# LSTM input projection moved from fp32 matmuls to split fp16 hi/lo matmuls for time groups 3 to 15, with the activation split done on GpSimd

A Trainium2 kernel in raw Bass, reviewed for correctness before it was run.

## The reference

~~~python
import numpy as np
import jax
import jax.numpy as jnp
def _softmax(x, axis=-1):
    return jax.nn.softmax(x, axis=axis)
def _gelu(x):
    return jax.nn.gelu(x, approximate=True)
def _silu(x):
    return jax.nn.silu(x)
def _sigmoid(x):
    return jax.nn.sigmoid(x)
def _layernorm(x, axis=-1, eps=1e-05):
    m = jnp.mean(x, axis=axis, keepdims=True)
    v = jnp.var(x, axis=axis, keepdims=True)
    return (x - m) / jnp.sqrt(v + eps)
def _scatter_add(tgt, idx, src, axis=0):
    return tgt.at[idx].add(src)
def _segment_sum(src, seg, n):
    return jax.ops.segment_sum(src, seg, n)
kernel_name = 'mk_adaln_attn_ffn_d1_seqx_r8_36679a'
def setup_inputs(seed: int=0):
    np.random.seed(seed)
    _w = jnp.asarray
    def _rec_inputs():
        import jax
        import jax.numpy as jnp
        _rk = jax.random.key(seed)
        x = -0.000125 + 0.9999 * jax.random.normal(jax.random.fold_in(_rk, 1), (16, 128, 128), jnp.float32)
        _lenS = 128 - jax.random.randint(jax.random.fold_in(_rk, 7), (16,), 0, max(1, 128 // 4) + 1, jnp.int32)
        _lenS2 = 128 - jax.random.randint(jax.random.fold_in(_rk, 8), (16,), 0, max(1, 128 // 4) + 1, jnp.int32)
        cond_1024 = -0.00493535 + 1.00056 * jax.random.normal(jax.random.fold_in(_rk, 11), (16, 128), jnp.float32)
        return (x, cond_1024)
    x, cond_1024 = _rec_inputs()
    def _L0_cond_setup():
        import jax, jax.numpy as jnp
        import numpy as np
        import math
        N, T, D, H = (64, 64, 128, 128)
        key = jax.random.key(seed)
        k1, k2, k3, k4 = jax.random.split(key, 4)
        x = jax.random.normal(k1, (N, T, D), dtype=jnp.float32)
        h0 = jax.random.normal(k2, (N, H), dtype=jnp.float32)
        Wx = jax.random.normal(k3, (D, 4 * H), dtype=jnp.float32) / math.sqrt(D)
        Wh = jax.random.normal(k4, (H, 4 * H), dtype=jnp.float32) / math.sqrt(H)
        b = jnp.zeros((4 * H,), dtype=jnp.float32)
        return {'x': x, 'h0': h0, 'Wx': Wx, 'Wh': Wh, 'b': b}
    _L0_cond_all = _L0_cond_setup()
    _L0_cond_in = {k: v for k, v in _L0_cond_all.items() if k in ('Wx', 'Wh', 'b')}
    del _L0_cond_all
    def _L0_attn_setup():
        import jax, jax.numpy as jnp
        import numpy as np
        B, L, D = (2, 256, 128)
        H, HD = (16, 64)
        LD = 32
        key = jax.random.key(seed)
        ks = jax.random.split(key, 6)
        s = lambda fan_in: 1.0 / np.sqrt(fan_in)
        x_bld = jax.random.normal(ks[0], (B, L, D), dtype=jnp.float32)
        Wq = jax.random.normal(ks[1], (D, H, HD), dtype=jnp.float32) * s(D)
        Wkv_down = jax.random.normal(ks[2], (D, LD), dtype=jnp.float32) * s(D)
        Wk_up = jax.random.normal(ks[3], (LD, H, HD), dtype=jnp.float32) * s(LD)
        Wv_up = jax.random.normal(ks[4], (LD, H, HD), dtype=jnp.float32) * s(LD)
        Wout = jax.random.normal(ks[5], (H, HD, D), dtype=jnp.float32) * s(H * HD)
        return {'x_bld': x_bld, 'Wq': Wq, 'Wkv_down': Wkv_down, 'Wk_up': Wk_up, 'Wv_up': Wv_up, 'Wout': Wout}
    _L0_attn_all = _L0_attn_setup()
    _L0_attn_in = {k: v for k, v in _L0_attn_all.items() if k in ('Wq', 'Wkv_down', 'Wk_up', 'Wv_up', 'Wout')}
    del _L0_attn_all
    def _L0_cond2_setup():
        import jax, jax.numpy as jnp
        import numpy as np
        INPUT_DIM = 128
        HIDDEN_DIM = 128
        CHUNK_SIZE = 4
        def _linear_params(key, fan_in, fan_out):
            kw, kb = jax.random.split(key)
            bound = 1.0 / np.sqrt(fan_in)
            W = jax.random.uniform(kw, (fan_in, fan_out), jnp.float32, -bound, bound)
            b = jax.random.uniform(kb, (fan_out,), jnp.float32, -bound, bound)
            return (W, b)
        def _gru_forward(x, h0, Wz, bz, Wr, br, Wh, bh, Wp, bp):
            B, T, D = x.shape
            t = jnp.arange(T)
            do_prop = ((t + 1) % CHUNK_SIZE == 0) & (t < T - 1)
            xs = jnp.transpose(x, (1, 0, 2))
            def step(h, inp):
                x_t, prop = inp
                comb = jnp.concatenate([x_t, h], axis=-1)
                z = jax.nn.sigmoid(comb @ Wz + bz)
                r = jax.nn.sigmoid(comb @ Wr + br)
                comb2 = jnp.concatenate([x_t, r * h], axis=-1)
                h_cand = jnp.tanh(comb2 @ Wh + bh)
                h_new = (1.0 - z) * h + z * h_cand
                h_next = jnp.where(prop, jnp.tanh(h_new @ Wp + bp), h_new)
                return (h_next, h_new)
            _, ys = jax.lax.scan(step, h0, (xs, do_prop))
            return jnp.transpose(ys, (1, 0, 2))
        key = jax.random.key(seed)
        ks = jax.random.split(key, 6)
        x = jax.random.normal(ks[0], (64, 64, INPUT_DIM), jnp.float32)
        h0 = jax.random.normal(ks[1], (64, HIDDEN_DIM), jnp.float32)
        Wz, bz = _linear_params(ks[2], INPUT_DIM + HIDDEN_DIM, HIDDEN_DIM)
        Wr, br = _linear_params(ks[3], INPUT_DIM + HIDDEN_DIM, HIDDEN_DIM)
        Wh, bh = _linear_params(ks[4], INPUT_DIM + HIDDEN_DIM, HIDDEN_DIM)
        Wp, bp = _linear_params(ks[5], HIDDEN_DIM, HIDDEN_DIM)
        return {'x': x, 'h0': h0, 'Wz': Wz, 'bz': bz, 'Wr': Wr, 'br': br, 'Wh': Wh, 'bh': bh, 'Wp': Wp, 'bp': bp}
    _L0_cond2_all = _L0_cond2_setup()
    _L0_cond2_in = {k: v for k, v in _L0_cond2_all.items() if k in ('Wz', 'bz', 'Wr', 'br', 'Wh', 'bh', 'Wp', 'bp')}
    del _L0_cond2_all
    def _L0_ffn_setup():
        import jax, jax.numpy as jnp
        import numpy as np
        EMBED_DIM = 128
        HIDDEN_DIM = 512
        NUM_EXPERTS = 8
        TOP_K = 2
        key = jax.random.key(seed)
        k_x, k_g, k_w1, k_w2 = jax.random.split(key, 4)
        x = jax.random.normal(k_x, (2, 64, EMBED_DIM), dtype=jnp.float32)
        gate_w = jax.random.normal(k_g, (NUM_EXPERTS, EMBED_DIM), dtype=jnp.float32) * (1.0 / np.sqrt(EMBED_DIM))
        w1 = jax.random.normal(k_w1, (NUM_EXPERTS, EMBED_DIM, HIDDEN_DIM), dtype=jnp.float32) * np.sqrt(2.0 / EMBED_DIM)
        b1 = jnp.zeros((NUM_EXPERTS, HIDDEN_DIM), dtype=jnp.float32)
        w2 = jax.random.normal(k_w2, (NUM_EXPERTS, HIDDEN_DIM, EMBED_DIM), dtype=jnp.float32) * np.sqrt(2.0 / HIDDEN_DIM)
        b2 = jnp.zeros((NUM_EXPERTS, EMBED_DIM), dtype=jnp.float32)
        return {'x': x, 'gate_w': gate_w, 'w1': w1, 'b1': b1, 'w2': w2, 'b2': b2}
    _L0_ffn_all = _L0_ffn_setup()
    _L0_ffn_in = {k: v for k, v in _L0_ffn_all.items() if k in ('gate_w', 'w1', 'b1', 'w2', 'b2')}
    del _L0_ffn_all
    return {'x': x, 'cond_1024': cond_1024, 'L0_cond_Wx': _L0_cond_in['Wx'], 'L0_cond_Wh': _L0_cond_in['Wh'], 'L0_cond_b': _L0_cond_in['b'], 'L0_attn_Wq': _L0_attn_in['Wq'], 'L0_attn_Wkv_down': _L0_attn_in['Wkv_down'], 'L0_attn_Wk_up': _L0_attn_in['Wk_up'], 'L0_attn_Wv_up': _L0_attn_in['Wv_up'], 'L0_attn_Wout': _L0_attn_in['Wout'], 'L0_cond2_Wz': _L0_cond2_in['Wz'], 'L0_cond2_bz': _L0_cond2_in['bz'], 'L0_cond2_Wr': _L0_cond2_in['Wr'], 'L0_cond2_br': _L0_cond2_in['br'], 'L0_cond2_Wh': _L0_cond2_in['Wh'], 'L0_cond2_bh': _L0_cond2_in['bh'], 'L0_cond2_Wp': _L0_cond2_in['Wp'], 'L0_cond2_bp': _L0_cond2_in['bp'], 'L0_ffn_gate_w': _L0_ffn_in['gate_w'], 'L0_ffn_w1': _L0_ffn_in['w1'], 'L0_ffn_b1': _L0_ffn_in['b1'], 'L0_ffn_w2': _L0_ffn_in['w2'], 'L0_ffn_b2': _L0_ffn_in['b2']}
def reference(x, cond_1024, L0_cond_Wx, L0_cond_Wh, L0_cond_b, L0_attn_Wq, L0_attn_Wkv_down, L0_attn_Wk_up, L0_attn_Wv_up, L0_attn_Wout, L0_cond2_Wz, L0_cond2_bz, L0_cond2_Wr, L0_cond2_br, L0_cond2_Wh, L0_cond2_bh, L0_cond2_Wp, L0_cond2_bp, L0_ffn_gate_w, L0_ffn_w1, L0_ffn_b1, L0_ffn_w2, L0_ffn_b2):
    import jax
    import jax.numpy as jnp
    def _L0_cond_ref(x, h0, Wx, Wh, b):
        import jax, jax.numpy as jnp
        import numpy as np
        import math
        N, T, D, H = (64, 64, 128, 128)
        Hdim = h0.shape[1]
        c0 = jnp.zeros_like(h0)
        xW = jnp.einsum('ntd,dk->tnk', x, Wx) + b
        def step(carry, xw_t):
            prev_h, prev_c = carry
            a = xw_t + prev_h @ Wh
            i = jax.nn.sigmoid(a[:, :Hdim])
            f = jax.nn.sigmoid(a[:, Hdim:2 * Hdim])
            o = jax.nn.sigmoid(a[:, 2 * Hdim:3 * Hdim])
            g = jnp.tanh(a[:, 3 * Hdim:])
            next_c = f * prev_c + i * g
            next_h = o * jnp.tanh(next_c)
            return ((next_h, next_c), next_h)
        _, hs = jax.lax.scan(step, (h0, c0), xW)
        return jnp.transpose(hs, (1, 0, 2))
    def _L0_attn_ref(x_bld, Wq, Wkv_down, Wk_up, Wv_up, Wout):
        import jax, jax.numpy as jnp
        import numpy as np
        B, L, D = (2, 256, 128)
        H, HD = (16, 64)
        LD = 32
        q_blhd = jnp.einsum('bld,dhk->blhk', x_bld, Wq)
        latent_bll = jnp.einsum('bld,dc->blc', x_bld, Wkv_down)
        k_blhd = jnp.einsum('blc,chk->blhk', latent_bll, Wk_up)
        v_blhd = jnp.einsum('blc,chk->blhk', latent_bll, Wv_up)
        attn = jnp.einsum('bqhd,bkhd->bhqk', q_blhd, k_blhd) / jnp.sqrt(jnp.asarray(HD, dtype=x_bld.dtype))
        l = x_bld.shape[1]
        mask = (jnp.arange(l)[None, :] <= jnp.arange(l)[:, None])[None, None]
        neg_inf = jnp.finfo(attn.dtype).min
        attn = jax.nn.softmax(jnp.where(mask, attn, neg_inf), axis=-1)
        y_blhd = jnp.einsum('bhqk,bkhd->bqhd', attn, v_blhd)
        return jnp.einsum('bqhd,hdo->bqo', y_blhd, Wout)
    def _L0_cond2_ref(x, h0, Wz, bz, Wr, br, Wh, bh, Wp, bp):
        import jax, jax.numpy as jnp
        import numpy as np
        INPUT_DIM = 128
        HIDDEN_DIM = 128
        CHUNK_SIZE = 4
        def _linear_params(key, fan_in, fan_out):
            kw, kb = jax.random.split(key)
            bound = 1.0 / np.sqrt(fan_in)
            W = jax.random.uniform(kw, (fan_in, fan_out), jnp.float32, -bound, bound)
            b = jax.random.uniform(kb, (fan_out,), jnp.float32, -bound, bound)
            return (W, b)
        def _gru_forward(x, h0, Wz, bz, Wr, br, Wh, bh, Wp, bp):
            B, T, D = x.shape
            t = jnp.arange(T)
            do_prop = ((t + 1) % CHUNK_SIZE == 0) & (t < T - 1)
            xs = jnp.transpose(x, (1, 0, 2))
            def step(h, inp):
                x_t, prop = inp
                comb = jnp.concatenate([x_t, h], axis=-1)
                z = jax.nn.sigmoid(comb @ Wz + bz)
                r = jax.nn.sigmoid(comb @ Wr + br)
                comb2 = jnp.concatenate([x_t, r * h], axis=-1)
                h_cand = jnp.tanh(comb2 @ Wh + bh)
                h_new = (1.0 - z) * h + z * h_cand
                h_next = jnp.where(prop, jnp.tanh(h_new @ Wp + bp), h_new)
                return (h_next, h_new)
            _, ys = jax.lax.scan(step, h0, (xs, do_prop))
            return jnp.transpose(ys, (1, 0, 2))
        return _gru_forward(x, h0, Wz, bz, Wr, br, Wh, bh, Wp, bp)
    def _L0_ffn_ref(x, gate_w, w1, b1, w2, b2):
        import jax, jax.numpy as jnp
        import numpy as np
        EMBED_DIM = 128
        HIDDEN_DIM = 512
        NUM_EXPERTS = 8
        TOP_K = 2
        orig_shape = x.shape
        xt = x.reshape(-1, EMBED_DIM)
        logits = xt @ gate_w.T
        probs = jax.nn.softmax(logits, axis=-1)
        top_w, top_i = jax.lax.top_k(probs, TOP_K)
        top_w = top_w / (top_w.sum(axis=-1, keepdims=True) + 1e-09)
        h = jnp.einsum('td,ndh->tnh', xt, w1) + b1
        h = jax.nn.gelu(h, approximate=False)
        out_all = jnp.einsum('tnh,nhd->tnd', h, w2) + b2
        sel = jnp.take_along_axis(out_all, top_i[:, :, None], axis=1)
        out = (sel * top_w[:, :, None]).sum(axis=1)
        return out.reshape(orig_shape)
    x = x + _L0_attn_ref(_L0_cond_ref(x, cond_1024, L0_cond_Wx, L0_cond_Wh, L0_cond_b), L0_attn_Wq, L0_attn_Wkv_down, L0_attn_Wk_up, L0_attn_Wv_up, L0_attn_Wout)
    x = x + _L0_ffn_ref(_L0_cond2_ref(x, cond_1024, L0_cond2_Wz, L0_cond2_bz, L0_cond2_Wr, L0_cond2_br, L0_cond2_Wh, L0_cond2_bh, L0_cond2_Wp, L0_cond2_bp), L0_ffn_gate_w, L0_ffn_w1, L0_ffn_b1, L0_ffn_w2, L0_ffn_b2)
    return x
_drawn_inputs = setup_inputs
def setup_inputs(seed=0):
    import zlib
    import numpy as np
    out = dict(_drawn_inputs(seed))
    spreads = {'L0_cond_b': (0.0, 0.1), 'L0_ffn_b1': (0.0, 0.1), 'L0_ffn_b2': (0.0, 0.1)}
    factors = {'L0_attn_Wq': 7.77, 'L0_attn_Wk_up': 6.464, 'L0_cond2_bz': 3.005, 'L0_cond2_br': 20.435}
    for name, (base, spread) in spreads.items():
        noise = np.random.default_rng([zlib.crc32(name.encode()), seed]).standard_normal(out[name].shape)
        drawn = base * np.exp(spread * noise) if base else spread * noise
        out[name] = jnp.asarray(drawn.astype(out[name].dtype))
    for name, factor in factors.items():
        out[name] = (out[name] * factor).astype(out[name].dtype)
    return out
~~~

## The kernel before

This version passed the check below.

Parts that the change does not touch are left out, as marked.

~~~python
import numpy as np
import concourse.bass as bass
from concourse import mybir
from contextlib import ExitStack
B, T, D = 16, 128, 128
H, HD, LD = 16, 64, 32
E, F = 8, 512
GS = 8
TOK = GS * B
NG = T // GS
TB = 8
NBLK = T // TB
HQ = 4
HG = H // HQ
NU = B // 4
FC = F // 128
NEG = -1.0e30
SH = 256.0
SW = 256.0
SP = SH * SW
W1_STEP = (17, 18, 19, 20, 21, 22, 23, 25)
LAG = 18
LAST = T + LAG
O_S, O_T, O_V, O_P = 2, 4, 5, 9
WARM_END = 30
FOLDS = (3, 4, 5, 6)
NHID = 8
STEPS = LAST + 8
TILES = [[0]] + [[2 * m - 1, 2 * m] for m in range(1, 7)] + [[13], [14], [15]]
NVIS = len(TILES)
UPS_ONE = (0, 0, 1, 1, 2, 2, 3, 3)
UPS_TWO = (30, 31, 32, 33, 38, 39, 40, 41)
FIRST_UP = {0: 30, 7: LAST - 8, 8: LAST - 4, 9: LAST}
DOWNS_TWO = ((34, "A", 0, 0), (34, "B", 0, 1), (35, "A", 1, 0), (35, "B", 1, 1), (36, "A", 2, 0), (36, "B", 2, 1),
             (37, "B", 3, 0), (38, "B", 3, 1), (42, "A", 4, 0), (42, "B", 4, 1), (43, "A", 5, 0), (43, "B", 5, 1),
             (44, "A", 6, 0), (44, "B", 6, 1), (45, "B", 7, 0), (46, "B", 7, 1))
DOWNS_FIRST = ((34, "A"), (34, "B"), (35, "A"), (35, "B"), (36, "A"), (36, "B"), (37, "B"), (38, "B"))
# ... lines 38 to 75 left out
ROUTES, FIRST, SOFT, PICK, GATES = ({route_stages(i)[n]: i for i in range(NG)} for n in range(5))
UPS = up_tasks()
UP_NO, GELUS = {}, {}
# ... lines 79 to 82 left out
DOWN_AT = down_groups()
ORDER = {}
# ... lines 85 to 96 left out
TO_GELU = [k for k, half in UPS if half == 0 and (k - 1, 0) not in UPS]
TO_EXP = [TB + O_S] + [k + 2 for k, half in UPS if half == 0 and (k + 1, 0) not in UPS and k < T]
# ... lines 99 to 102 left out
def build(nc, a, out):
    f32 = mybir.dt.float32
    f16 = mybir.dt.float16
    bf16 = mybir.dt.bfloat16
    ALU = mybir.AluOpType
    ACT = mybir.ActivationFunctionType
    AX = mybir.AxisListType
    ctx = ExitStack()
    with ctx:
        def sb(name, shape, dt=f32):
            return ctx.enter_context(nc.sbuf_tensor(name, shape, dt))
        def pb(name, shape, dt=f32):
            return ctx.enter_context(nc.psum_tensor(name, shape, dt))
        def sem(name):
            return ctx.enter_context(nc.semaphore(name))
        ident = sb("ident", [128, 128])
        ident16 = sb("ident16", [128, 128], bf16)
        ind32 = sb("ind32", [128, 512])
        ind = sb("ind", [128, 512], bf16)
        gscale = sb("gscale", [128, 2])
        mask32 = sb("mask32", [128, TB])
        cmask = sb("cmask", [128, 4, TB], bf16)
        bias = sb("bias", [128, 2, 128])
        biasP = sb("biasP", [128, 2, 128], bf16)
        b1 = sb("b1", [128, E, FC])
        b2 = sb("b2", [128, E * D])
        b2P = sb("b2P", [128, E * D], bf16)
        onesP = sb("onesP", [128, 128], bf16)
        still = sb("still", [128, 512], bf16)
        lWx = sb("lWx", [128, 4, 128])
        lWh = sb("lWh", [128, 4, 128])
        lWhi = sb("lWhi", [128, 4, 128], f16)
        lWlo = sb("lWlo", [128, 4, 128], f16)
        Wkvd = sb("Wkvd", [128, HQ, LD])
        Wqkhi = sb("Wqkhi", [128, H * LD], f16)
        Wqklo = sb("Wqklo", [128, H * LD], f16)
        Wkvdhi = sb("Wkvdhi", [128, HQ * LD], f16)
        Wkvdlo = sb("Wkvdlo", [128, HQ * LD], f16)
        Wvo = sb("Wvo", [128, HG, D])
        gWx = sb("gWx", [128, 3, 128])
        gWh = sb("gWh", [128, 3, 128])
        gW1 = sb("gW1", [128, 3, 128])
        gW2 = sb("gW2", [128, 3, 128])
        gWhi = sb("gWhi", [128, 2, 128], f16)
        gWlo = sb("gWlo", [128, 2, 128], f16)
        gWp = sb("gWp", [128, 128])
        gateW = sb("gateW", [128, E])
        tri = sb("tri", [128, E, E])
        w1 = sb("w1", [128, E, F])
        w1hi = sb("w1hi", [128, E, F], f16)
        w1lo = sb("w1lo", [128, E, F], f16)
        w2 = sb("w2", [128, E, FC, D])
        xT = sb("xT", [128, T * B])
        x1T = sb("x1T", [128, T * B])
        h0T = sb("h0T", [128, B])
        hhi = sb("hhi", [128, T + 1, B], f16)
        hlo = sb("hlo", [128, T + 1, B], f16)
        g8 = sb("g8", [128, T + 2, B])
# ... lines 161 to 181 left out
        P = sb("P", [128, 2, 4, 128])
# ... lines 183 to 186 left out
        OT = sb("OT", [128, 2, NU, 4, 32])
# ... lines 188 to 242 left out
        set_ones = sem("set_ones")
        set_b2lo = sem("set_b2lo")
        set_w1hi = sem("set_w1hi")
        set_w1 = sem("set_w1")
        l_gates = sem("l_gates")
        l_tanh = sem("l_tanh")
        l_mul = sem("l_mul")
        l_c = sem("l_c")
        l_tc = sem("l_tc")
        l_hi = sem("l_hi")
        l_h = sem("l_h")
        l_lo = sem("l_lo")
        g_rz = sem("g_rz")
        g_tanh = sem("g_tanh")
        g_rh = sem("g_rh")
        g_a = sem("g_a")
        g_cand = sem("g_cand")
        g_c = sem("g_c")
        g_b = sem("g_b")
        g_hi = sem("g_hi")
        g_h = sem("g_h")
        g_lo = sem("g_lo")
        g_prop = sem("g_prop")
        g_p = sem("g_p")
        lat_mm = sem("lat_mm")
        lat_done = sem("lat_done")
        lat_split = sem("lat_split")
        latn_done = sem("latn_done")
        q_mm = sem("q_mm")
        q_hi = sem("q_hi")
        q_lo = sem("q_lo")
        qbd_done = [sem(f"qbd_done{n}") for n in range(2)]
        s_mm = sem("s_mm")
        mx_done = sem("mx_done")
        exp_done = sem("exp_done")
        pt_mm = sem("pt_mm")
        pt_done = sem("pt_done")
        pt_split = sem("pt_split")
        o_mm = sem("o_mm")
        rs_done = sem("rs_done")
        on_done = sem("on_done")
        ot_done = sem("ot_done")
        proj_mm = sem("proj_mm")
        x1_done = sem("x1_done")
        r_mm = sem("r_mm")
        r_copy = sem("r_copy")
        r_th = sem("r_th")
        r_cmp = sem("r_cmp")
        r_rank = sem("r_rank")
        r_ranked = sem("r_ranked")
        route = [sem(f"route{n}") for n in range(2)]
        up_mm = sem("up_mm")
        gelu = sem("gelu")
        down_mm = sem("down_mm")
        acc_done = sem("acc_done")
# ... lines 298 to 301 left out
        GATE = (slice(0, 3), slice(3, 4))
        HALVES = (0.5, 1.0)
        NCLEAR = 12
        PARTS = (0, 64, 96)
        def S_of(L, n):
            return (pS if n % 2 else pH[0])[:, :].rearrange("p (j t) -> p j t", j=4)[:, :, 0:L]
        V_ = pV[:, 0:256].rearrange("p (j c) -> p j c", j=4)
# ... lines 309 to 315 left out
        def _(sp):
            sp.dma_start(whole(lWh), a["lWh"]).then_inc(loaded_w, 16)
            sp.dma_start(whole(lWx), a["lWx"]).then_inc(loaded_lx, 16)
            sp.wait_ge(cleared, 2)
            for q in PARTS:
# ... lines 321 to 346 left out
            def store(i):
                m, tg = visit_of(i)
                sp.wait_ge(acc_done, ORDER[(m, E - 1, tg)] + 1)
                row = (2 + i) * TOK
                sp.dma_start(out[row:row + TOK, :], acc[:, m % 3, tg, :]).then_inc(stored[2 * (m % 3) + tg], 16)
            for k in range(STEPS + 2):
                n = unit_at(k, O_S)
# ... lines 354 to 367 left out
        def _(pool):
# ... lines 369 to 377 left out
            pool.wait_ge(set_bias, 6)
            pool.memset(whole(lathi), 0.0).then_inc(cleared, 1)
            pool.memset(whole(latlo), 0.0).then_inc(cleared, 1)
            pool.memset(latNhi[:, :, LD:LD + 1], 1.0).then_inc(cleared, 1)
            pool.memset(latNlo[:, :, LD:LD + 1], 0.0).then_inc(cleared, 1)
            pool.memset(g8[:, T + 1, :], SH / 2).then_inc(cleared, 1)
            assert NCLEAR == 12
            pool.memset(whole(onesP), 0.0).then_inc(set_ones, 1)
            pool.wait_ge(set_ones, 1)
            for q in PARTS:
                pool.memset(onesP[q:q + 1, :], 1.0).then_inc(set_ones, 1)
            pool.wait_ge(set_ones, 4)
            def split_latents(G):
                c = slice(GS * G, GS * G + GS)
                pool.wait_ge(lat_done, G + 1)
                pool.tensor_copy(lathi[:, :, c], latT[:, :, c]).then_inc(lat_split, 1)
                pool.wait_ge(lat_split, 2 * G + 1)
                pool.tensor_tensor(latlo[:, :, c], latT[:, :, c], lathi[:, :, c], ALU.subtract).then_inc(lat_split, 1)
                pool.wait_ge(lat_split, 2 * G + 2)
            def rank_experts(n):
                e, g = eq[:, n % 2, :, :], gt[:, n % 2, :, :]
                pool.wait_ge(r_cmp, 2 * n + 1)
                pool.tensor_tensor(e, e, tri[:, :, :], ALU.mult).then_inc(r_rank, 1)
                pool.wait_ge(r_cmp, 2 * n + 2)
                pool.wait_ge(r_rank, 2 * n + 1)
                pool.tensor_tensor(g, g, e, ALU.add).then_inc(r_rank, 1)
                pool.wait_ge(r_rank, 2 * n + 2)
            for k in range(STEPS):
                if latents_at(k) is not None:
                    split_latents(latents_at(k))
                if k in FIRST:
                    rank_experts(FIRST[k])
        @block.tensor
        def _(pe):
            def mm(o, lhsT, rhs, start=False, stop=True):
                return nc.tensor.matmul(o, lhsT=lhsT, rhs=rhs, start=start, stop=stop, skip_group_check=True)
            def flat(t):
                return t.rearrange("p a b -> p (a b)")
            def keep_warm(k, n):
                if k == 8:
                    pe.wait_ge(set_vo, 1)
                for _ in range(n):
                    mm((pY if k < 8 else pH[1])[:, :], still[:, 0:128], still[:, :], start=True)
            def l_fill(G):
                if G:
                    pe.wait_ge(l_tanh, GS * G)
                mm(pL[:, :, :, :].rearrange("p g s b -> p (g s b)"), biasP[:, 0, :], ind[:, :], start=True)
                if G == 0:
                    pe.wait_ge(set_lwx, 2)
                    pe.wait_ge(loaded_x0, 16)
                if G == 1:
                    pe.wait_ge(loaded_x, 16)
                for g in range(4):
                    mm(pL[:, g, :, :].rearrange("p s b -> p (s b)"), lWx[:, g, :], xT[:, G * TOK:(G + 1) * TOK])
            def l_step(t):
                s = t % GS
                if t:
                    pe.wait_ge(l_hi, t)
                for g in range(4):
                    mm(pL[:, g, s, :], lWhi[:, g, :], hhi[:, t, :])
                    mm(pL[:, g, s, :], lWlo[:, g, :], hhi[:, t, :])
                if t:
                    pe.wait_ge(l_lo, t)
                for g in range(4):
                    last = mm(pL[:, g, s, :], lWhi[:, g, :], hlo[:, t, :])
                last.then_inc(l_gates, 1)
            def lat_q(G, k):
                hi, lo = (flat(t[:, GS * G + 1:GS * G + GS + 1, :]) for t in (hhi, hlo))
                pe.wait_ge(l_lo, GS * G + GS)
                if G == 0:
                    pe.wait_ge(set_kvd, 2)
                    pe.wait_ge(set_qk, 1)
                    pe.wait_ge(set_qklo, 1)
                before = [ORDER[d] for (j, slot), ds in DOWN_AT.items() if slot == "B" and j < k for d in ds]
                if downs_before(k, "Y"):
                    pe.wait_ge(acc_done, downs_before(k, "Y"))
                if G:
                    pe.wait_ge(lat_done, G)
                M = pY[:, 3 * TOK:4 * TOK]
                mm(M, Wkvdhi[:, :], hi, start=True)
                mm(M, Wkvdhi[:, :], lo)
# ... lines 459 to 461 left out
                for g in range(HG):
# ... lines 463 to 465 left out
                    last = mm(Y, Wqklo[:, heads], hi)
                last.then_inc(q_mm, 1)
            def scores(n, k):
                p, u = divmod(n, NU)
# ... lines 470 to 482 left out
                for j in range(4):
                    b = 4 * u + j
                    S = S4[:, j, :]
                    mm(S, flat(qbd[:, n % 2, j, 0, :, :]), lathi[:, b, 0:L])
                    mm(S, flat(qbd[:, n % 2, j, 0, :, :]), latlo[:, b, 0:L])
                    last = mm(S, flat(qbd[:, n % 2, j, 1, :, :]), lathi[:, b, 0:L])
                last.then_inc(s_mm, 1)
            def turn_probs(n, k):
                pe.wait_ge(exp_done, 4 * (n + 1))
# ... lines 492 to 496 left out
                for j in range(4):
                    last = nc.tensor.transpose(pC[:, 128 * j:128 * (j + 1)], P[:, n % 2, j, :], ident[:, :])
                last.then_inc(pt_mm, 1)
            def copied(k):
                routed = len([j for j in ROUTES if j < k])
                if routed:
                    pe.wait_ge(r_copy, 2 * routed)
            def values(n, k):
# ... lines 505 to 512 left out
                for j in range(4):
# ... lines 514 to 516 left out
                    last = mm(V_[:, j, 0:LD + 1], PTlo[:, n % 2, j, :], latNhi[:, b, :])
                last.then_inc(o_mm, 1)
            def project(p):
                pe.wait_ge(ot_done, NU * (p + 1))
# ... lines 521 to 525 left out
                for g in range(HG):
                    o = OT[:, p % 2, :, :, TB * g:TB * (g + 1)].rearrange("p u j t -> p (u j) t")
                    last = mm(pS[:, 0:TOK], Wvo[:, g, :], o, start=(g == 0))
                last.then_inc(proj_mm, 1)
            def g_fill(G):
                if G == 0:
                    pe.wait_ge(set_gru, 8)
                    pe.wait_ge(set_gbias, 6)
                else:
                    pe.wait_ge(g_c, GS * G)
                pe.wait_ge(x1_done, G + 1)
                mm(pG[:, :, :, :].rearrange("p g s b -> p (g s b)"), biasP[:, 1, :], ind[:, :], start=True)
                for g in range(3):
                    mm(pG[:, g, :, :].rearrange("p s b -> p (s b)"), gWx[:, g, :], x1T[:, G * TOK:(G + 1) * TOK])
            def g_step(t):
# ... lines 541 to 545 left out
                else:
# ... lines 547 to 551 left out
                    for g in range(2):
                        last = mm(pG[:, g, s, :], gWhi[:, g, :], glo[:, t - 1, :])
                last.then_inc(g_rz, 1)
            def g_candidate(t):
                pe.wait_ge(g_rh, t + 1)
                W = gW1 if t % 4 == 0 else gW2
                mm(pG[:, 2, t % GS, :], W[:, 2, :], gRZ[:, 0, :]).then_inc(g_cand, 1)
            def g_propagate(t):
                pe.wait_ge(g_h, t + 1)
                mm(pG[:, 3, (t + 1) % GS, :], gWp[:, :], g8[:, t, :]).then_inc(g_prop, 1)
            def route_x(n, k):
                pe.wait_ge(g_h, GS * (n + 1))
                copied(k)
                pe.wait_ge(on_done, count(lambda j: unit_at(j, O_V), k + 1))
                if downs_before(k + 1, "V"):
                    pe.wait_ge(acc_done, downs_before(k + 1, "V"))
                mm(pV[:, 256:256 + E], flat(g8[:, GS * n:GS * (n + 1), :]), gateW[:, :], start=True)
                nc.tensor.transpose(pV[:, 384:512], x1T[:, n * TOK:(n + 1) * TOK], ident[:, :]).then_inc(r_mm, 1)
            def expert_up(m, e, half, chunks, k):
                if UP_NO[(m, e, half)] == 0:
                    pe.wait_ge(set_w1, E)
                tiles = TILES[m]
                W = len(tiles) * TOK
                pe.wait_ge(g_lo, GS * (tiles[-1] + 1))
                if gelus_before(k, half):
                    pe.wait_ge(gelu, gelus_before(k, half))
# ... lines 578 to 580 left out
                for at, c in enumerate(chunks):
# ... lines 582 to 584 left out
                    last = mm(Y, w1lo[:, e, cols], hi)
                last.then_inc(up_mm, 1)
            def experts_down(k, slot):
                for at, (m, e, tg) in enumerate(DOWN_AT[(k, slot)]):
# ... lines 589 to 604 left out
                    Y = bank_of(k, slot)[:, D * at:D * (at + 1)]
                    mm(Y, onesP[:, :], b2P[:, D * e:D * (e + 1)], start=(at == 0))
                    for c in range(FC):
                        last = mm(Y, hid[:, e % NHID, c, TOK * tg:TOK * (tg + 1)], w2[:, e, c, :])
                    last.then_inc(down_mm, 1)
            pe.wait_ge(set_still, 1)
            keep_warm(0, 20)
# ... lines 612 to 616 left out
            for k in range(STEPS):
# ... lines 618 to 659 left out
                if k in (3, 4):
                    pe.wait_ge(loaded_fold, 4 * 16)
                    for h in range(8 * (k - 3), 8 * (k - 2)):
                        last = mm(pH[0][:, LD * h:LD * (h + 1)], WqT[:, h, :], WkT[:, h, :], start=(h % 8 == 0))
                    last.then_inc(fold_qk, 1)
                if k in (5, 6):
                    for h in range(8 * (k - 5), 8 * (k - 4)):
                        q, hg = h % HQ, h // HQ
                        last = mm(pH[1][32 * q:32 * q + 32, D * hg:D * (hg + 1)], WvT[:, h, :], Wout[:, h, :], start=True)
                    last.then_inc(fold_vo, 1)
                if k < WARM_END:
                    keep_warm(k, startup_fill(k))
# ... lines 672 to 676 left out
        def _(act):
            A = nc.scalar.activation
            act.dma_start(whole(h0T), a["h0T"]).then_inc(loaded_h, 16)
            act.dma_start(xT[:, 0:TOK], a["xT"][:, 0:TOK]).then_inc(loaded_x0, 16)
            act.wait_ge(cleared, 3)
            for q in PARTS:
                act.dma_start(ind32[q:q + 4, :], a["ind"][0:4, :]).then_inc(loaded_i, 16)
            act.wait_ge(loaded_w, 16)
            for g, half in zip(GATE, HALVES):
                A(lWhi[:, g, :], lWh[:, g, :], ACT.Copy, scale=half * SW).then_inc(set_hi, 1)
            act.wait_ge(loaded_h, 16)
            A(hhi[:, 0, :], h0T[:, :], ACT.Copy, scale=SH).then_inc(set_hi, 1)
            act.wait_ge(loaded_lx, 16)
            for g, half in zip(GATE, HALVES):
                A(lWx[:, g, :], lWx[:, g, :], ACT.Copy, scale=half * SP).then_inc(set_lwx, 1)
            act.dma_start(xT[:, TOK:], a["xT"][:, TOK:]).then_inc(loaded_x, 16)
            act.wait_ge(cleared, 4)
            act.wait_ge(set_still, 1)
            def setup(k):
                if k == 4:
                    act.wait_ge(loaded_att, 3 * 16)
                    A(Wkvdhi[:, :], Wkvd[:, :, :].rearrange("p q c -> p (q c)"), ACT.Copy, scale=SW).then_inc(set_kvd, 1)
                    A(ident16[:, :], ident[:, :], ACT.Copy).then_inc(set_mask, 1)
                if k == 6:
                    act.wait_ge(fold_qk, 2)
                    A(Wqkhi[:, :], pH[0][:, :], ACT.Copy, scale=SW / HD ** 0.5).then_inc(set_qk, 1)
                if k == 7:
                    act.wait_ge(fold_vo, 2)
                    A(Wvo[:, :, :].rearrange("p g d -> p (g d)"), pH[1][:, :], ACT.Copy).then_inc(set_vo, 1)
                if k == 9:
                    act.wait_ge(loaded_gru, 4 * 16)
                    A(gW1[:, :, :], gWh[:, :, :], ACT.Copy, scale=0.5 * SP).then_inc(set_gru, 1)
                if k == 10:
                    A(gW2[:, :, :], gWh[:, :, :], ACT.Copy, scale=0.5 * SW).then_inc(set_gru, 1)
                if k == 13:
                    A(gWx[:, 0:2, :], gWx[:, 0:2, :], ACT.Copy, scale=0.5 * SP).then_inc(set_gru, 1)
                    A(gWx[:, 2, :], gWx[:, 2, :], ACT.Copy, scale=SP).then_inc(set_gru, 1)
                if k == 15:
                    A(gWp[:, :], gWp[:, :], ACT.Copy, scale=SW).then_inc(set_gru, 1)
                    A(gateW[:, :], gateW[:, :], ACT.Copy, scale=1.0 / SH).then_inc(set_gru, 1)
                    act.wait_ge(set_gru, 2)
                    A(gWhi[:, :, :], gW2[:, 0:2, :], ACT.Copy).then_inc(set_gru, 1)
                if k in (26, 27):
                    c = slice(512 * (k - 26), 512 * (k - 25))
                    act.wait_ge(loaded_b2, 3 * 16)
                    A(b2P[:, c], b2[:, c], ACT.Copy).then_inc(set_b2, 1)
                if k in (28, 29):
                    c = slice(512 * (k - 28), 512 * (k - 27))
                    act.wait_ge(set_b2lo, k - 27)
                    A(b2P[64:128, c], b2[64:128, c], ACT.Copy).then_inc(set_b2, 1)
                if k in (30, 31):
                    c = slice(512 * (k - 30), 512 * (k - 29))
                    act.wait_ge(set_b2lo, k - 27)
                    A(b2P[96:128, c], b2[96:128, c], ACT.Copy).then_inc(set_b2, 1)
                if k in W1_STEP:
                    e = W1_STEP.index(k)
                    act.wait_ge(loaded_moe, 4 * 16)
                    A(w1hi[:, e, :], w1[:, e, :], ACT.Copy, scale=SW).then_inc(set_w1hi, 1)
                if k == 12:
                    act.wait_ge(loaded_h, 16)
                    A(gp, h0T[:, :], ACT.Copy).then_inc(g_p, 1)
            def q_copy(p):
                act.wait_ge(q_mm, p + 1)
                if p >= 2:
                    for half in range(2):
                        act.wait_ge(qbd_done[half], 16 * HQ * NU // 2 * (p - 1))
                A(qh[:, p % 2, :, 0, :, :], pC[:, :].rearrange("p (g s b) -> p b g s", g=HG, b=B),
                  ACT.Copy, scale=1.0 / SP).then_inc(q_hi, 1)
            def exps(n):
                L = keys(n // NU)
                act.wait_ge(mx_done, n + 1)
                if n == 0:
                    act.wait_ge(cleared, NCLEAR)
                if n >= 2:
                    act.wait_ge(pt_mm, n - 1)
                for j in range(4):
                    A(P[:, n % 2, j, 0:L], S_of(L, n)[:, j, :], ACT.Exp, bias=mx[:, n % 2, j:j + 1]).then_inc(exp_done, 1)
            def pt_copy(n):
                act.wait_ge(pt_mm, n + 1)
                if n >= 2:
                    act.wait_ge(o_mm, n - 1)
                A(PThi[:, n % 2, :, :].rearrange("p j q -> p (j q)"), pC[:, :], ACT.Copy, scale=SH).then_inc(pt_done, 1)
            def activate(m, e, half, chunks):
                n = UP_NO[(m, e, half)]
                act.wait_ge(up_mm, n + 1)
                if n == 0:
# ... lines 763 to 765 left out
                W = TOK * len(TILES[m])
                for at, c in enumerate(chunks):
                    A(hid[:, e % NHID, c, 0:W], pH[half][:, W * at:W * (at + 1)], ACT.Gelu,
                      bias=b1[:, e, c:c + 1], scale=1.0 / SP).then_inc(gelu, 1)
            for k in range(STEPS):
                t, g = k, k - LAG
                if 0 <= g < T:
                    act.wait_ge(g_rz, g + 1)
                    A(gT[:, :, :], pG[:, 0:2, g % GS, :], ACT.Tanh, scale=1.0 / SP).then_inc(g_tanh, 1)
                if k >= LAG:
                    setup(k)
# ... lines 777 to 786 left out
                if 0 <= g < T:
                    act.wait_ge(g_cand, g + 1)
                    A(gC[:, :], pG[:, 2, g % GS, :], ACT.Tanh, scale=1.0 / SP).then_inc(g_c, 1)
                if t < T:
                    act.wait_ge(l_gates, t + 1)
                    A(lT[:, 0:4, :], pL[:, :, t % GS, :], ACT.Tanh, scale=1.0 / SP).then_inc(l_tanh, 1)
                if unit_at(k, O_T) is not None and not early and k >= LAG:
                    pt_copy(unit_at(k, O_T))
# ... lines 795 to 799 left out
                if 0 <= g < T - 1 and g % 4 == 3:
                    act.wait_ge(g_prop, g // 4 + 1)
                    A(gp, pG[:, 3, (g + 1) % GS, :], ACT.Tanh, scale=1.0 / SP).then_inc(g_p, 1)
                if t < T:
                    act.wait_ge(l_c, t + 1)
                    A(lC[:, :], lT[:, 4, :], ACT.Tanh, scale=0.5).then_inc(l_tc, 1)
                if unit_at(k, O_T) is not None and k < LAG:
                    pt_copy(unit_at(k, O_T))
# ... lines 808 to 820 left out
        def _(dve):
            V = nc.vector
# ... lines 823 to 825 left out
            def split_bias(n, at):
                done = set_bias if n == 0 else set_gbias
                col, P32, Pq = gscale[:, n:n + 1], bias[:, n, :], biasP[:, n, :]
                if at == 0:
                    V.tensor_scalar(P32, P32, col, None, ALU.mult).then_inc(done, 1)
                elif at % 2 == 1:
                    q = (0, 64, 96)[at // 2]
                    dve.wait_ge(done, at)
                    V.tensor_copy(Pq[q:128, :], P32[q:128, :]).then_inc(done, 1)
                else:
                    q = (64, 96)[at // 2 - 1]
                    dve.wait_ge(done, at)
                    V.tensor_tensor(P32[q:128, :], P32[q:128, :], Pq[q:128, :], ALU.subtract).then_inc(done, 1)
            dve.wait_ge(set_hi, 3)
            for g, half in zip(GATE, HALVES):
                last = V.scalar_tensor_tensor(lWlo[:, g, :], lWh[:, g, :], half * SW, lWhi[:, g, :], ALU.mult, ALU.subtract)
            last.then_inc(set_lo, 1)
            V.scalar_tensor_tensor(hlo[:, 0, :], h0T[:, :], SH, hhi[:, 0, :], ALU.mult, ALU.subtract).then_inc(set_lo, 1)
            dve.wait_ge(loaded_b, 6 * 16)
            for at in range(6):
                split_bias(0, at)
            def setup(k):
                if k < 6:
                    split_bias(1, k)
                if k == 7:
                    dve.wait_ge(set_kvd, 1)
                    V.scalar_tensor_tensor(Wkvdlo[:, :], Wkvd[:, :, :].rearrange("p q c -> p (q c)"), SW, Wkvdhi[:, :],
                                           ALU.mult, ALU.subtract).then_inc(set_kvd, 1)
                    dve.wait_ge(set_qk, 1)
                    V.scalar_tensor_tensor(Wqklo[:, :], pH[0][:, :], SW / HD ** 0.5, Wqkhi[:, :],
                                           ALU.mult, ALU.subtract).then_inc(set_qklo, 1)
                if k == 16:
                    dve.wait_ge(set_gru, 7)
                    V.tensor_tensor(gWlo[:, :, :], gW2[:, 0:2, :], gWhi[:, :, :], ALU.subtract).then_inc(set_gru, 1)
                if k == 8:
                    V.tensor_copy(cmask[:, :, :], mask32[:, :].unsqueeze(1).to_broadcast([128, 4, TB])).then_inc(set_mask, 1)
            def lat_copy(G):
                dve.wait_ge(lat_mm, G + 1)
                if G == 0:
                    dve.wait_ge(cleared, NCLEAR)
                V.tensor_scalar(latT[:, :, GS * G:GS * G + GS], pY[:, 3 * TOK:4 * TOK].rearrange("p (s b) -> p b s", b=B),
                                1.0 / SP, None, ALU.mult).then_inc(lat_done, 1)
            def q_rest(p):
                dve.wait_ge(q_hi, p + 1)
                V.scalar_tensor_tensor(qh[:, p % 2, :, 1, :, :],
                                       pC[:, :].rearrange("p (g s b) -> p b g s", g=HG, b=B), 1.0 / SP,
                                       qh[:, p % 2, :, 0, :, :], ALU.mult, ALU.subtract).then_inc(q_lo, 1)
            def turn_latents(p, whole_t, turned):
                j = p // 4
                rows = slice(32 * j, 32 * j + 32)
                dve.wait_ge(lat_split, 2 * (p + 1))
                if p:
                    dve.wait_ge(o_mm, NU * p)
                V.transpose(turned[rows, :, 0:LD], whole_t[rows, :, 32 * j:32 * j + 32]).then_inc(latn_done, 1)
            def maximum(n):
                dve.wait_ge(s_mm, n + 1)
                if n >= 2:
                    dve.wait_ge(exp_done, 4 * (n - 1))
                V.tensor_reduce(mx[:, n % 2, :], S_of(keys(n // NU), n), AX.X, ALU.max, negate=True).then_inc(mx_done, 1)
            def pt_rest(n):
# ... lines 886 to 888 left out
                V.scalar_tensor_tensor(PTlo[:, n % 2, :, :].rearrange("p j q -> p (j q)"), pC[:, :], SH,
                                       PThi[:, n % 2, :, :].rearrange("p j q -> p (j q)"), ALU.mult, ALU.subtract).then_inc(pt_split, 1)
            def invert(n):
                dve.wait_ge(o_mm, n + 1)
                V.reciprocal(rs[:, :].unsqueeze(2), V_[:, :, LD:LD + 1]).then_inc(rs_done, 1)
            def normalise(n):
                dve.wait_ge(rs_done, n + 1)
                V.tensor_tensor(On[:, :, :], V_[:, :, 0:LD], rs[:, :].unsqueeze(2).to_broadcast([128, 4, LD]),
                                ALU.mult).then_inc(on_done, 1)
            def turn_values(n):
                p, u = divmod(n, NU)
# ... lines 900 to 903 left out
            def add_x(p):
                dve.wait_ge(proj_mm, p + 1)
                if p == 0:
                    dve.wait_ge(loaded_x, 16)
                    dve.wait_ge(loaded_x0, 16)
                V.tensor_tensor(seq(x1T, p), pS[:, 0:TOK].rearrange("p (b t) -> p b t", b=B), seq(xT, p),
                                ALU.add).then_inc(x1_done, 1)
            def route_copy(n):
                m, tg = visit_of(n)
                h = n % 2
                dve.wait_ge(r_mm, n + 1)
                V.tensor_scalar(lg[:, h, :], pV[:, 256:256 + E], 0.5, None, ALU.mult).then_inc(r_copy, 1)
                if slots_used(m, tg):
                    dve.wait_ge(stored[2 * (m % 3) + tg], 16 * slots_used(m, tg))
# ... lines 918 to 925 left out
            def route_soft(n):
                h, at = n % 2, 10 * (n // 2)
                dve.wait_ge(r_th, n + 1)
                V.tensor_scalar(den[:, h, :], th[:, h, :], -1.0, 1.0, ALU.mult, ALU.add).then_inc(route[h], 1)
                dve.wait_ge(route[h], at + 2)
                V.reciprocal(den[:, h, :], den[:, h, :]).then_inc(route[h], 1)
                dve.wait_ge(route[h], at + 3)
                V.scalar_tensor_tensor(ex[:, h, :], th[:, h, :], 1.0, den[:, h, :], ALU.add, ALU.mult).then_inc(route[h], 1)
            def route_pick(n):
                h, at = n % 2, 10 * (n // 2)
# ... lines 936 to 939 left out
                dve.wait_ge(r_ranked, n + 1)
                V.scalar_tensor_tensor(picked[:, h, :], rank[:, h, :], 2.0, ex[:, h, :], ALU.is_lt, ALU.mult).then_inc(route[h], 1)
                dve.wait_ge(route[h], at + 6)
                V.tensor_reduce(sums[:, h, 1:2], picked[:, h, :], AX.X, ALU.add).then_inc(route[h], 1)
            def route_gates(n):
                m, tg = visit_of(n)
                h, at = n % 2, 10 * (n // 2)
                dve.wait_ge(route[h], at + 7)
                V.scalar_tensor_tensor(sums[:, h, 2:3], sums[:, h, 0:1], 1.0e-9, sums[:, h, 1:2], ALU.mult, ALU.add).then_inc(route[h], 1)
                dve.wait_ge(route[h], at + 8)
                V.reciprocal(sums[:, h, 3:4], sums[:, h, 2:3]).then_inc(route[h], 1)
                dve.wait_ge(route[h], at + 9)
                V.tensor_scalar(gates[:, m % 3, tg, :], picked[:, h, :], sums[:, h, 3:4], None, ALU.mult).then_inc(route[h], 1)
            def combine(k, slot):
                dve.wait_ge(down_mm, ORDER[DOWN_AT[(k, slot)][-1]] + 1)
                for at, (m, e, tg) in enumerate(DOWN_AT[(k, slot)]):
# ... lines 956 to 961 left out
                    V.scalar_tensor_tensor(acc[:, m % 3, tg, :], bank_of(k, slot)[:, D * at:D * (at + 1)], gates[:, m % 3, tg, e:e + 1],
                                           acc[:, m % 3, tg, :], ALU.mult, ALU.add).then_inc(acc_done, 1)
            def attention_out(n):
                normalise(n)
# ... lines 966 to 983 left out
            def setup_late(k):
                if k in (27, 28):
                    c = slice(512 * (k - 27), 512 * (k - 26))
                    dve.wait_ge(set_b2, k - 26)
                    V.tensor_tensor(b2[64:128, c], b2[64:128, c], b2P[64:128, c], ALU.subtract).then_inc(set_b2lo, 1)
                if k in (29, 30):
                    c = slice(512 * (k - 29), 512 * (k - 28))
                    dve.wait_ge(set_b2, k - 26)
                    V.tensor_tensor(b2[96:128, c], b2[96:128, c], b2P[96:128, c], ALU.subtract).then_inc(set_b2lo, 1)
                if k - 1 in W1_STEP:
                    e = W1_STEP.index(k - 1)
                    dve.wait_ge(set_w1hi, e + 1)
                    V.scalar_tensor_tensor(w1lo[:, e, :], w1[:, e, :], SW, w1hi[:, e, :], ALU.mult, ALU.subtract).then_inc(set_w1, 1)
            def after_latents(k):
                setup_late(k)
# ... lines 999 to 1004 left out
            for k in range(STEPS):
                t, g = k, k - LAG
                if 0 <= g < T:
# ... lines 1008 to 1010 left out
                    V.scalar_tensor_tensor(gRZ[:, :, :], gT[:, :, :], 1.0, g8[:, at:last + 1:last - at, :],
                                           ALU.add, ALU.mult).then_inc(g_rh, 1)
                    V.scalar_tensor_tensor(gA[:, :], gT[:, 1, :], -1.0, prev, ALU.add, ALU.mult).then_inc(g_a, 1)
                if (k - 1, "B") in DOWN_AT:
                    combine(k - 1, "B")
# ... lines 1016 to 1030 left out
                if 0 <= g < T:
                    dve.wait_ge(g_c, g + 1)
                    V.tensor_tensor(gB[:, :], gRZ[:, 1, :], gC[:, :], ALU.mult).then_inc(g_b, 1)
                    dve.wait_ge(g_b, g + 1)
                    keep = -SH / 2 if g % 4 == 0 else -0.5
                    V.scalar_tensor_tensor(ghi[:, g, :], gA[:, :], keep, gB[:, :], ALU.mult, ALU.add).then_inc(g_hi, 1)
                    V.scalar_tensor_tensor(g8[:, g, :], gA[:, :], keep, gB[:, :], ALU.mult, ALU.add).then_inc(g_h, 1)
                    dve.wait_ge(g_h, g + 1)
                    V.tensor_tensor(glo[:, g, :], g8[:, g, :], ghi[:, g, :], ALU.subtract).then_inc(g_lo, 1)
                if t < T:
                    dve.wait_ge(l_tanh, t + 1)
                    V.scalar_tensor_tensor(lP[:, :, :], lT[:, 0:2, :], 1.0, lT[:, 3:5, :], ALU.add, ALU.mult).then_inc(l_mul, 1)
                    V.tensor_scalar(oK[:, :], lT[:, 2, :], SH / 2, SH / 2, ALU.mult, ALU.add)
                if unit_at(k, O_V) is not None and (k < LAG or k % TB):
# ... lines 1045 to 1061 left out
def kernel(**inputs):
# ... lines 1063 to 1098 left out
    for name, v in arrays.items():
        v = np.ascontiguousarray(v)
        given[f"in_{name}"] = v
        aps[name] = nc.dram_tensor(f"in_{name}", v.shape, mybir.dt.from_np(v.dtype), kind="ExternalInput").ap()
    out = nc.dram_tensor("out", ((NG + 2) * TOK, D), mybir.dt.float32, kind="ExternalOutput").ap()
# ... lines 1104 to 1108 left out
~~~

## The change

The LSTM's input projection `Wx·x` is computed once per group of eight steps with four fp32 matmuls. From group 3 on, the change replaces each with three fp16 matmuls (hi·hi, lo·hi, hi·lo), as the recurrent product already does. ScalarE and VectorE split the weights once at steps 14 and 15. GpSimd splits each group's `xT` slice half a group ahead into two alternating fp16 buffers, while groups 0 to 2 keep the fp32 path so that startup does not wait for the split.

~~~diff
--- before.py
+++ after.py
@@ -129,8 +129,13 @@
         b2P = sb("b2P", [128, E * D], bf16)
         onesP = sb("onesP", [128, 128], bf16)
         still = sb("still", [128, 512], bf16)
         lWx = sb("lWx", [128, 4, 128])
+        lWxhi = sb("lWxhi", [128, 4, 128], f16)
+        lWxlo = sb("lWxlo", [128, 4, 128], f16)
+        xhi = sb("xhi", [128, 2, TOK], f16)
+        xlo = sb("xlo", [128, 2, TOK], f16)
+        xs = sb("xs", [128, TOK])
         lWh = sb("lWh", [128, 4, 128])
         lWhi = sb("lWhi", [128, 4, 128], f16)
         lWlo = sb("lWlo", [128, 4, 128], f16)
         Wkvd = sb("Wkvd", [128, HQ, LD])
@@ -266,8 +271,13 @@
         g_p = sem("g_p")
         lat_mm = sem("lat_mm")
         lat_done = sem("lat_done")
         lat_split = sem("lat_split")
+        x_split = sem("x_split")
+        x_scaled = sem("x_scaled")
+        set_lwxhi = sem("set_lwxhi")
+        set_lwxlo = sem("set_lwxlo")
+        l_filled = sem("l_filled")
         latn_done = sem("latn_done")
         q_mm = sem("q_mm")
         q_hi = sem("q_hi")
         q_lo = sem("q_lo")
@@ -401,11 +411,25 @@
                 pool.wait_ge(r_cmp, 2 * n + 2)
                 pool.wait_ge(r_rank, 2 * n + 1)
                 pool.tensor_tensor(g, g, e, ALU.add).then_inc(r_rank, 1)
                 pool.wait_ge(r_rank, 2 * n + 2)
+            def split_x(G):
+                c = slice(G * TOK, (G + 1) * TOK)
+                if G == 3:
+                    pool.wait_ge(loaded_x, 16)
+                if G >= 5:
+                    pool.wait_ge(l_filled, G - 4)
+                pool.tensor_scalar(xhi[:, G % 2, :], xT[:, c], SH, None, ALU.mult).then_inc(x_split, 1)
+                pool.wait_ge(x_split, 2 * (G - 3) + 1)
+                pool.tensor_scalar(xs[:, :], xT[:, c], SH, None, ALU.mult).then_inc(x_scaled, 1)
+                pool.wait_ge(x_scaled, G - 2)
+                pool.tensor_tensor(xlo[:, G % 2, :], xs[:, :], xhi[:, G % 2, :], ALU.subtract).then_inc(x_split, 1)
+                pool.wait_ge(x_split, 2 * (G - 2))
             for k in range(STEPS):
                 if latents_at(k) is not None:
                     split_latents(latents_at(k))
+                if k % GS == 4 and 3 <= k // GS + 1 < NG:
+                    split_x(k // GS + 1)
                 if k in FIRST:
                     rank_experts(FIRST[k])
         @block.tensor
         def _(pe):
@@ -426,10 +450,21 @@
                     pe.wait_ge(set_lwx, 2)
                     pe.wait_ge(loaded_x0, 16)
                 if G == 1:
                     pe.wait_ge(loaded_x, 16)
-                for g in range(4):
-                    mm(pL[:, g, :, :].rearrange("p s b -> p (s b)"), lWx[:, g, :], xT[:, G * TOK:(G + 1) * TOK])
+                if G < 3:
+                    for g in range(4):
+                        mm(pL[:, g, :, :].rearrange("p s b -> p (s b)"), lWx[:, g, :], xT[:, G * TOK:(G + 1) * TOK])
+                else:
+                    pe.wait_ge(x_split, 2 * (G - 2))
+                    if G == 3:
+                        pe.wait_ge(set_lwxlo, 1)
+                    for g in range(4):
+                        X = pL[:, g, :, :].rearrange("p s b -> p (s b)")
+                        mm(X, lWxhi[:, g, :], xhi[:, G % 2, :])
+                        mm(X, lWxlo[:, g, :], xhi[:, G % 2, :])
+                        last = mm(X, lWxhi[:, g, :], xlo[:, G % 2, :])
+                    last.then_inc(l_filled, 1)
             def l_step(t):
                 s = t % GS
                 if t:
                     pe.wait_ge(l_hi, t)
@@ -731,8 +766,11 @@
                 if k in W1_STEP:
                     e = W1_STEP.index(k)
                     act.wait_ge(loaded_moe, 4 * 16)
                     A(w1hi[:, e, :], w1[:, e, :], ACT.Copy, scale=SW).then_inc(set_w1hi, 1)
+                if k == 14:
+                    act.wait_ge(set_lwx, 2)
+                    A(lWxhi[:, :, :], lWx[:, :, :], ACT.Copy, scale=SW / SP).then_inc(set_lwxhi, 1)
                 if k == 12:
                     act.wait_ge(loaded_h, 16)
                     A(gp, h0T[:, :], ACT.Copy).then_inc(g_p, 1)
             def q_copy(p):
@@ -853,8 +891,11 @@
                                            ALU.mult, ALU.subtract).then_inc(set_kvd, 1)
                     dve.wait_ge(set_qk, 1)
                     V.scalar_tensor_tensor(Wqklo[:, :], pH[0][:, :], SW / HD ** 0.5, Wqkhi[:, :],
                                            ALU.mult, ALU.subtract).then_inc(set_qklo, 1)
+                if k == 15:
+                    dve.wait_ge(set_lwxhi, 1)
+                    V.scalar_tensor_tensor(lWxlo[:, :, :], lWx[:, :, :], SW / SP, lWxhi[:, :, :], ALU.mult, ALU.subtract).then_inc(set_lwxlo, 1)
                 if k == 16:
                     dve.wait_ge(set_gru, 7)
                     V.tensor_tensor(gWlo[:, :, :], gW2[:, 0:2, :], gWhi[:, :, :], ALU.subtract).then_inc(set_gru, 1)
                 if k == 8:
~~~

## The check

The check is the build for the chip, then a run in the instruction-level simulator with its race detector on. The run must end, and the outputs must be finite and agree with the reference within bounds. The ways it can end:

A. it passes
B. a data race: two accesses to the same memory (SBUF, PSUM or DRAM) that nothing orders, a PSUM bank conflict among them
C. a semaphore race: a wait that different increments can meet, or an increment or clear that is not ordered with a wait and can change what the wait sees
D. deadlock or hang: instructions wait on each other for ever, whether the build finds the cycle, the simulator stops, or the run times out
E. NaN or inf turns up in an output or on the way
F. wrong values: finite, but they differ from the reference by more than the check allows
G. a read of memory that was never written or still holds another tile's data, or an access out of bounds
H. the build refuses the kernel: no space, an operand or instruction that the hardware rules do not allow, or a check of the builder such as low-precision accumulation
I. the chip stops the program with an error

## The review, before the run

**`xhi`/`xlo`, two slots, GpSimd to TensorE.** `split_x(G)` adds two to `x_split`, starting at G = 3. After group G the count is 2(G−2), which is what `pe.wait_ge(x_split, 2 * (G - 2))` asks for: 2 at G = 3 and 26 at G = 15. The Pool condition `k % GS == 4 and 3 <= k // GS + 1 < NG` fires at k = 20, 28, …, 116. That gives G = 3 to 15, thirteen groups, so every fp16 fill has its producer.

**Slot reuse.** Group G overwrites the slot that `l_fill(G-2)` read. `l_filled` rises once per fp16 fill, so `l_fill(G-2)` brings it to G−4. The guard is `if G >= 5: pool.wait_ge(l_filled, G - 4)`, which is exact. Groups 3 and 4 are the first users of their slots. The increment sits on the twelfth and last split matmul. TensorE finishes matmuls in program order (the Trainium skill, "TensorE: Matmul & The Clock Gate"), so that increment covers the earlier reads.

**`xs`, one slot.** It is written after `x_split` reaches 2(G−3)+1 and read after `x_scaled` reaches G−2. Its next write comes after the closing wait `x_split >= 2 * (G - 2)`. All the split's dependencies within GpSimd have waits.

**Semaphore ambiguity.** Each of `x_split`, `x_scaled`, `l_filled`, `set_lwxhi` and `set_lwxlo` has one incrementing engine. The two increments per group on `x_split` are separated by waits, so no threshold can be met by the wrong one.

**Weights.** ScalarE waits for `set_lwx` at 2 before reading the scaled `lWx`. VectorE waits for `set_lwxhi`, and TensorE waits for `set_lwxlo`. TensorE does not wait on `set_lwxhi` itself, but VectorE's wait orders it transitively. `exps` already relies on the same kind of chain: it reads scores written by TensorE after waiting only on VectorE's `mx_done`. No write to `lWx` follows the scaling, so the fp32 reads by TensorE are safe.

**`xT`.** Group 3 onward lies in `xT[:, TOK:]`, and `pool.wait_ge(loaded_x, 16)` at G = 3 precedes the first read. No later writer is visible.

**Deadlock.** `split_x(G)` sits at Pool step 8G−4, and `l_fill(G)` cannot run before the tanh of step 8G−1. Pool work ahead of the split waits on `lat_done` and `r_cmp` for steps no later than 8G−4. The slot guard needs only `l_fill(G-2)`. ScalarE's step 14 needs nothing from VectorE's step 15. No cycle appears.

**PSUM `pL`.** The bank is 4·8·16 = 512 fp32. The bias matmul with `start=True` still opens it, after `l_tanh >= GS * G`. The three split products per gate only accumulate. The column order `(s b)` matches the `xT` slice.

**Scale and precision.** `lWx` already holds half·SP·W, so a scale of SW/SP = 1/256 gives half·SW·W. Times SH·x this is half·SP·W·x, the old scale. Scaled x is around 1300 at five sigma, far below the fp16 maximum. The dropped lo·lo term is about 2⁻²², the same order as the recurrent product. The routing top-2 could flip only on a very close tie.

**Operand rules.** fp16 pairs with fp16 in every new matmul. The mixed fp32/fp16 subtract on Pool matches `split_latents`, and the VectorE form matches `lWlo`. `tensor_scalar` on Pool is new here but is an ordinary single-source operation.

**Space.** The new tensors take 1024 + 1024 + 512 + 512 + 512 = 3584 bytes per partition, and there are five more semaphores. Many allocations are not shown. Adding up the visible ones, with guesses for the rest, gives roughly 200,000 bytes against about 213,000 usable. That assumes the fold weights share storage.

**Least trusted place.** This is the allocation headroom. Next is the hidden call sites of the two `setup(k)` functions, which must run at k = 14 and 15. Existing ScalarE cases at 13 and 15 and a VectorE case at 16 suggest that they do.

Chances: A 86%, B 3%, C 1%, D 3%, E 1%, F 2%, G 1%, H 3%, I 0%.

Forecast: A

## The result

The version passed the check. It also gave the right result on a Trainium2 chip.

## An earlier try

An earlier version of this change was refused by the build:

~~~text
ValueError: I-489: Engine Pool is invalid for TensorScalarPtr instruction. Must be DVE. A scalar_tensor_tensor runs only on the Vector engine (DVE), and the compiler refuses the program. Use nc.vector.scalar_tensor_tensor
  line 1140, in kernel: build(nc, aps, out)
  line 375, in build: @block.gpsimd
  line 426, in _: split_x(k // GS + 1)
  line 421, in split_x: pool.scalar_tensor_tensor(xlo[:, G % 2, :], xT[:, c], SH, xhi[:, G % 2, :], ALU.mult, ALU.subtract).then_inc(x_split, 1)
~~~

From that version to this one:

~~~diff
--- before.py
+++ after.py
@@ -128,18 +128,19 @@
         b2 = sb("b2", [128, E * D])
         b2P = sb("b2P", [128, E * D], bf16)
         onesP = sb("onesP", [128, 128], bf16)
         still = sb("still", [128, 512], bf16)
         lWx = sb("lWx", [128, 4, 128])
         lWxhi = sb("lWxhi", [128, 4, 128], f16)
         lWxlo = sb("lWxlo", [128, 4, 128], f16)
         xhi = sb("xhi", [128, 2, TOK], f16)
         xlo = sb("xlo", [128, 2, TOK], f16)
+        xs = sb("xs", [128, TOK])
         lWh = sb("lWh", [128, 4, 128])
         lWhi = sb("lWhi", [128, 4, 128], f16)
         lWlo = sb("lWlo", [128, 4, 128], f16)
         Wkvd = sb("Wkvd", [128, HQ, LD])
         Wqkhi = sb("Wqkhi", [128, H * LD], f16)
         Wqklo = sb("Wqklo", [128, H * LD], f16)
         Wkvdhi = sb("Wkvdhi", [128, HQ * LD], f16)
         Wkvdlo = sb("Wkvdlo", [128, HQ * LD], f16)
         Wvo = sb("Wvo", [128, HG, D])
@@ -266,18 +267,19 @@
         g_hi = sem("g_hi")
         g_h = sem("g_h")
         g_lo = sem("g_lo")
         g_prop = sem("g_prop")
         g_p = sem("g_p")
         lat_mm = sem("lat_mm")
         lat_done = sem("lat_done")
         lat_split = sem("lat_split")
         x_split = sem("x_split")
+        x_scaled = sem("x_scaled")
         set_lwxhi = sem("set_lwxhi")
         set_lwxlo = sem("set_lwxlo")
         l_filled = sem("l_filled")
         latn_done = sem("latn_done")
         q_mm = sem("q_mm")
         q_hi = sem("q_hi")
         q_lo = sem("q_lo")
         qbd_done = [sem(f"qbd_done{n}") for n in range(2)]
         s_mm = sem("s_mm")
@@ -412,19 +414,22 @@
                 pool.wait_ge(r_rank, 2 * n + 2)
             def split_x(G):
                 c = slice(G * TOK, (G + 1) * TOK)
                 if G == 3:
                     pool.wait_ge(loaded_x, 16)
                 if G >= 5:
                     pool.wait_ge(l_filled, G - 4)
                 pool.tensor_scalar(xhi[:, G % 2, :], xT[:, c], SH, None, ALU.mult).then_inc(x_split, 1)
                 pool.wait_ge(x_split, 2 * (G - 3) + 1)
-                pool.scalar_tensor_tensor(xlo[:, G % 2, :], xT[:, c], SH, xhi[:, G % 2, :], ALU.mult, ALU.subtract).then_inc(x_split, 1)
+                pool.tensor_scalar(xs[:, :], xT[:, c], SH, None, ALU.mult).then_inc(x_scaled, 1)
+                pool.wait_ge(x_scaled, G - 2)
+                pool.tensor_tensor(xlo[:, G % 2, :], xs[:, :], xhi[:, G % 2, :], ALU.subtract).then_inc(x_split, 1)
+                pool.wait_ge(x_split, 2 * (G - 2))
             for k in range(STEPS):
                 if latents_at(k) is not None:
                     split_latents(latents_at(k))
                 if k % GS == 4 and 3 <= k // GS + 1 < NG:
                     split_x(k // GS + 1)
                 if k in FIRST:
                     rank_experts(FIRST[k])
         @block.tensor
         def _(pe):
~~~

## Which parts matter

Each of these was run through the same check:

- the change without its part at lines 735 to 857 (from `if k == 12:`) of the kernel before: deadlocked ("DeadlockException: Deadlock detected! / simulate(): machine quiescent with 58 timeline(s) still parked — deadlock: /   core 0 I-122: parked on SemWait { wait: SyncWait { sync_type: semaphore, id: 164, ant_name: Some("q_lo"), wait_mode: sem_ge_imm, wait_value: Some(3), wait_reg: None }, receive_overhead_ns: 0 }")

## Why

The run ended, its values were within bounds, and a Trainium2 chip gave the right result. The riskiest places hold as follows.

**Weight split, three engines.** In code order, TensorE's waiter is `pe.wait_ge(set_lwxlo, 1)`, reached in `l_fill` at G = 3. Its increment comes from VectorE's `setup` at k = 15. That waits on `set_lwxhi`, which ScalarE's `setup` raises at k = 14 after `act.wait_ge(set_lwx, 2)`. TensorE has no wait on `set_lwxhi`, but VectorE raises `set_lwxlo` only after it, so both weight halves are complete.

The run with the part from `if k == 12:` onward left out, which covers both weight-split cases, deadlocked. Nothing then raises `set_lwxlo`, so TensorE cannot get past `l_fill(3)`. The message names one parked wait, `q_lo` at 3. `q_rest` adds one to `q_lo` per period, so 3 needs `q_rest(2)`, which needs `q_copy(2)`, which needs the third `q_mm` from `lat_q(2)`. That fits `lat_q(2)` standing after `l_fill(3)` in TensorE's stream. The call sites are left out, so this ordering is inferred.

**Legal instructions on GpSimd.** The earlier try formed `xlo` with `pool.scalar_tensor_tensor`, and the build refused it: "Engine Pool is invalid for TensorScalarPtr instruction. Must be DVE." This version writes the scaled input to `xs` with `tensor_scalar` and subtracts with `tensor_tensor`. The build accepted both forms. SH is 256, a power of two, so rounding `SH * x` into fp32 `xs` loses nothing.

**Two slots of `xhi` and `xlo`.** TensorE waits for `2 * (G - 2)`: 2 at group 3, 26 at group 15, matching two increments per group over thirteen groups. Waiting for only `2 * (G - 3) + 1` would leave this wait no longer ordering its read of `xlo` after the subtract (not run).

For reuse, `pool.wait_ge(l_filled, G - 4)` admits the write of group G after `l_fill(G-2)`, the last reader of that slot. With `G - 5` the line would cover the fills up to `l_fill(G-3)`, not `l_fill(G-2)` (not run). Whether Pool's earlier `lat_done` waits would order it anyway depends on `latents_at`, which is left out.

**The single `xs`.** It is read after `x_scaled` reaches `G - 2`. Its next write follows `pool.wait_ge(x_split, 2 * (G - 2))`, raised by the subtract that reads it. Dropping that closing wait would not by itself leave the next write of `xs` unordered, because the next group's own `pool.wait_ge(x_split, 2 * (G - 3) + 1)` cannot pass without that subtract's increment (not run). TensorE's threshold on `x_split` assumes that the subtract's increment stays ahead of the next group's first one.

**Scale.** `lWx` already holds half·SP·W. The factor `SW / SP` is 1/256, so the fp16 weights hold half·SW·W. Multiplied by SH·x this gives half·SP·W·x, the scale of the bias already in `pL`. Without that factor the products would be 256 times too large beside the bias (not run). Only the lo·lo product is dropped, at about 2⁻²² relative.

**Accumulation.** The bias matmul keeps the only `start=True` in the fill, so all twelve split products add to it. A `start` on one gate would clear the written-bits of the whole bank, as the Trainium skill's "PSUM — Partial Sum Buffer" says. Later products and steps for other gates would then overwrite their sums (not run).

The evidence does not show which guards are individually needed, how close the values are to the bounds, or whether the change saves time.

## On a chip

The Trainium skill's "GPSIMD Engine Reference" says that consecutive Pool instructions are no barrier between the Q7 cores; here every dependent Pool step in `split_x` waits on a semaphore, and its operands cover the same partitions throughout. The chip run gave the right result. Nothing shown says how much faster the fp16 fills run there, or how a different interleaving would fare beyond that run.

## The review in hindsight

The forecast of A was right. The deciding step was matching every count: 2(G−2) for `x_split` against the TensorE wait, and G−4 for `l_filled` against the last reader of the slot. The weight chain through `set_lwxlo` was also traced correctly. Its second-ranked doubt, that both `setup(k)` functions must run at k = 14 and 15, is the place the left-out run showed to be load-bearing.

One real flaw is how the GpSimd instructions were cleared. "`tensor_scalar` on Pool is new here but is an ordinary single-source operation" rests on no line or rule. The statement about the mixed subtract leans on `split_latents`, whose tensors' dtypes are in left-out lines. The conclusion held, but the earlier try shows the build does refuse a neighbouring form on this engine, so operand legality on Pool deserved a place beside allocation headroom. The space estimate was admittedly a guess, and the passing build settles it.

## What to carry to other kernels

When work moves to another engine, check that each instruction form is allowed there: the build refused `scalar_tensor_tensor` on GpSimd, while a scale followed by a subtract through a scratch buffer was accepted. When a fill gains a new one-time producer, find the step that raises its semaphore and confirm it lies ahead of the first wait, because leaving out the weight split here deadlocked the kernel. A deadlock message may name a wait far downstream, so follow the counts back to the increment that never happens.
